# A change to a kernel

A Trainium2 kernel in Tile for eight cores. Each change is traced through the code before it is run; then its result is given, and at the end why.

## The inputs

From the reference program:

~~~python
kernel_name = 'mk_adaln_d1_jaxref_r4_a59ed6'
~~~

The reference program's inputs, by name, type and shape, before any split over the cores:

~~~text
L0_attn_x: bfloat16 [1, 2048, 1024]
L0_attn_A_log: bfloat16 [1024, 16]
L0_attn_D: bfloat16 [1024]
L0_attn_x_proj_w: bfloat16 [64, 1024]
L0_attn_dt_proj_w: bfloat16 [1024, 32]
L0_attn_dt_proj_b: bfloat16 [1024]
L0_ffn_gate_w: bfloat16 [2752, 1024]
L0_ffn_up_w: bfloat16 [2752, 1024]
L0_ffn_down_w: bfloat16 [1024, 2752]
L0_ffn_gate_a: bfloat16 [16, 1024]
L0_ffn_gate_b: bfloat16 [2752, 16]
L0_ffn_up_a: bfloat16 [16, 1024]
L0_ffn_up_b: bfloat16 [2752, 16]
L0_ffn_down_a: bfloat16 [16, 2752]
L0_ffn_down_b: bfloat16 [1024, 16]
L0_c: bfloat16 [1, 1024]
L0_wmod: bfloat16 [1024, 6144]
~~~

## The kernel

This version passes the check below.

~~~python
import concourse.bass as bass
import concourse.tile as tile
from concourse import mybir
from concourse.masks import make_identity
BF = mybir.dt.bfloat16
F32 = mybir.dt.float32
ALU = mybir.AluOpType
ACT = mybir.ActivationFunctionType
AX = mybir.AxisListType
GROUPS = [list(range(8))]
MESH = ("core_a", "core_b", "hbm")
D = 1024
NT = 2048
NS = 16
HO = 344
HS = [128, 128, 88]
EPS = 1e-5
CHUNKS = [512, 512, 512, 256, 256]
DVE_HC = (6, 7, 14, 15)
DVE_HC0 = (0, 1, 2, 3, 6, 7, 8, 9, 12, 13, 14, 15)
def input_shard_spec():
    return {
        "L0_attn_x": (None, MESH, None),
        "L0_attn_A_log": (MESH, None),
        "L0_attn_D": (MESH,),
        "L0_attn_dt_proj_w": (MESH, None),
        "L0_attn_dt_proj_b": (MESH,),
        "L0_ffn_gate_w": (MESH, None),
        "L0_ffn_up_w": (MESH, None),
        "L0_ffn_gate_b": (MESH, None),
        "L0_ffn_up_b": (MESH, None),
        "L0_ffn_down_w": (None, MESH),
        "L0_ffn_down_a": (None, MESH),
    }
def kernel(tc, ins, outs):
    nc = tc.nc
    pid = nc.partition_id()
    x = ins["L0_attn_x"]
    wmod = ins["L0_wmod"]
    out = outs[0]
    cst = tc.tile_pool(name="cst", bufs=1)
    scn = tc.tile_pool(name="scn", bufs=2)
    psp = tc.tile_pool(name="psp", bufs=1, space=bass.MemoryType.PSUM)
    with cst as cst, scn as scn, psp as psp:
        ident = cst.tile([128, 128], BF, name="ident")
        onec = cst.tile([128, 1], BF, name="onec")
        mhalf = cst.tile([128, 1], F32, name="mhalf")
        hn = cst.tile([128, NS, 512], BF, name="hn")
        hTo = cst.tile([128, NT], BF, name="hTo")
        xTo = cst.tile([128, 8, 256], BF, name="xTo")
        dt = cst.tile([128, NT], F32, name="dt")
        Aneg = cst.tile([128, NS], F32, name="Aneg")
        dtb = cst.tile([128, 1], F32, name="dtb")
        gao = cst.tile([128, 1], F32, name="gao")
        sbo = cst.tile([128, 1], F32, name="sbo")
        cbo = cst.tile([128, 1], F32, name="cbo")
        BT = cst.tile([128, 16, NS], BF, name="BT")
        dgD = cst.tile([128, 128], BF, name="dgD")
        gT = cst.tile([128, 8, HO], BF, name="gT")
        uT = cst.tile([128, 8, HO], BF, name="uT")
        dT = cst.tile([128, 3, D], BF, name="dT")
        bc_dram = nc.dram_tensor("bc_dram", [16, 8, 256], BF)
        pro_cm = tc.tile_pool(name="pro", bufs=1)
        pro = pro_cm.__enter__()
        ms_cm = tc.manual_schedule()
        ms_cm.__enter__()
        xn = pro.tile([128, 2, D], BF, name="xn")
        cT = pro.tile([128, 8], BF, name="cT")
        al = pro.tile([128, NS], BF, name="al")
        wm = pro.tile([128, 8, 256], BF, name="wm")
        wx = pro.tile([64, D], BF, name="wx")
        dd = pro.tile([128, 1], BF, name="dd")
        dw = pro.tile([128, 32], BF, name="dw")
        db_ = pro.tile([128, 1], BF, name="db_")
        nc.sync.dma_start(out=xn[:, 0, :], in_=x[0, 0:128, :])
        nc.scalar.dma_start(out=xn[:, 1, :], in_=x[0, 128:256, :])
        nc.sync.dma_start(out=cT[:], in_=ins["L0_c"][0, :].rearrange("(p k) -> p k", p=128))
        nc.scalar.dma_start(out=al[:], in_=ins["L0_attn_A_log"][:, :])
        nc.sync.dma_start(out=wx[:], in_=ins["L0_attn_x_proj_w"][:, :])
        nc.sync.dma_start(out=wm[:], in_=wmod[:, bass.ds(pid * 256, 256)].rearrange("(p k) c -> p k c", p=128))
        nc.sync.dma_start(out=dw[:], in_=ins["L0_attn_dt_proj_w"][:, :])
        nc.sync.dma_start(out=db_[:], in_=ins["L0_attn_dt_proj_b"][:].rearrange("(p o) -> p o", o=1))
        nc.sync.dma_start(out=dd[:], in_=ins["L0_attn_D"][:].rearrange("(p o) -> p o", o=1))
        p = {"raw": [], "la": []}
        p["gub"] = pro.tile([128, 2, 3, 112], BF, name="gub")
        nc.gpsimd.memset(p["gub"][:], 0.0)
        for nm in ("gate", "up"):
            t = pro.tile([128, 3, D], BF, name="raw_" + nm)
            nc.gpsimd.memset(t[64:128, 2, :], 0.0)
            p["raw"].append(t)
        def raw_load(j):
            nm = ("gate", "up")[j]
            t = p["raw"][j]
            src = ins[f"L0_ffn_{nm}_w"]
            if j == 1:
                nc.vector.memset(t[0:1, :, 0:1], 0.0)
            for h in range(3):
                if j == 0 and h == 1:
                    return
                nc.sync.dma_start(out=t[:HS[h], h], in_=src[128 * h:128 * h + HS[h], :])
        def raw_rest():
            t = p["raw"][0]
            src = ins["L0_ffn_gate_w"]
            nc.vector.memset(t[0:1, 1:3, 0:1], 0.0)
            for h in range(1, 3):
                nc.sync.dma_start(out=t[:HS[h], h], in_=src[128 * h:128 * h + HS[h], :])
        def lora_load(j):
            nm = ("gate", "up")[j]
            src = ins[f"L0_ffn_{nm}_b"]
            nc.sync.dma_start(out=p["gub"][:, j, 0:2, 96:112], in_=src[0:256, :].rearrange("(k p) r -> p k r", p=128))
            nc.sync.dma_start(out=p["gub"][0:88, j, 2, 96:112], in_=src[256:344, :])
            nc.sync.dma_start(out=p["raw"][j][96:112, 2, :], in_=ins[f"L0_ffn_{nm}_a"][:, :])
        lora_load(0)
        wg = pro.tile([128, 4, 8, 128], BF, name="wg")
        nc.sync.dma_start(out=wg[:, 0], in_=wmod[:, bass.ds(pid * 128 + 2048, 128)].rearrange("(p k) c -> p k c", p=128))
        raw_load(0)
        lora_load(1)
        make_identity(nc, ident[:])
        nc.vector.memset(onec[:], 1.0 / 1024)
        nc.vector.memset(mhalf[:], -0.5)
        warm = pro.tile([128, 512], BF, name="warm")
        nc.vector.memset(warm[:], 0.0)
        junk = psp.tile([128, 512], F32, name="junk", tag="z", bufs=1)
        def spin(n):
            for _ in range(n):
                nc.tensor.matmul(junk[:], warm[:, 0:128], warm[:], start=True, stop=True, skip_group_check=True)
        spin(10)
        def lora_t():
            for j in range(2):
                nc.gpsimd.tensor_copy(p["gub"][0:88, j, 2, 0:88], ident[0:88, 0:88])
            tail = p["tail"] = pro.tile([112, 2, HO], BF, name="tail")
            bp = psp.tile([112, 2, 3, 128], BF, name="bpp", tag="sm")
            for j in range(2):
                for k in range(3):
                    m = HS[k]
                    nc.tensor.transpose(bp[:, j, k, :m], p["gub"][:m, j, k, :], ident[:m, :m])
            for j in range(2):
                nc.scalar.copy(tail[:, j, :], bp[:, j].rearrange("p k t -> p (k t)")[:, :HO])
        def w_in(j, k):
            wp = psp.tile([128, 512], F32, name="wp", tag="gu", bufs=3)
            r = p["raw"][j]
            d = slice(128 * k, 128 * k + 128)
            nc.tensor.matmul(wp[:, :HO], r[0:112, 2, d], p["tail"][:, j, :], start=True, stop=False, skip_group_check=True)
            for h in range(2):
                nc.tensor.matmul(wp[:, 128 * h:128 * h + 128], r[:, h, d], ident[:], start=False, stop=(h == 1), skip_group_check=True)
            p["w", j, k] = wp
        def w_in2(j, k):
            nc.scalar.copy((gT, uT)[j][:, k, :], p["w", j, k][:, :HO])
        xh = pro.tile([128, 2, D], BF, name="xh")
        xhT = pro.tile([128, 8, 256], BF, name="xhT")
        th = pro.tile([128, 8], F32, name="th")
        sc = pro.tile([128, 8], BF, name="sc")
        epst = pro.tile([128, 1], F32, name="epst")
        sqd = pro.tile([128, 1], F32, name="sqd")
        nc.vector.memset(epst[:], EPS)
        nc.scalar.activation(sqd[:], epst[:], ACT.Tanh)
        nc.scalar.activation(th[:], cT[:], ACT.Tanh, scale=0.5)
        nc.scalar.activation(Aneg[:], al[:], ACT.Exp)
        nc.scalar.activation(sqd[:], epst[:], ACT.Sqrt)
        mv = pro.tile([128, 2, 2], F32, name="mv")
        rs = pro.tile([128, 2], F32, name="rs")
        for a in range(2):
            st = pro.tile([128, 2, 6], F32, name="st", tag="st", bufs=2)
            for q in range(2):
                nc.vector.bn_stats(st[:, q, :], xn[:, a, 512 * q:512 * q + 512])
            nc.vector.bn_aggr(mv[:, a], st[:])
            nc.scalar.activation(rs[:, a:a + 1], mv[:, a, 1:2], ACT.Sqrt, bias=epst[:])
        nc.vector.tensor_scalar(th[:], th[:], 0.5, 0.5, ALU.mult, ALU.add)
        nc.vector.tensor_tensor(sc[:], th[:], cT[:], ALU.mult)
        for a in range(2):
            nc.vector.reciprocal(rs[:, a:a + 1], rs[:, a:a + 1])
            nc.vector.tensor_scalar(xh[:, a, :], xn[:, a, :], mv[:, a, 0:1], rs[:, a:a + 1], ALU.subtract, ALU.mult)
        wxT = pro.tile([128, 8, 64], BF, name="wxT")
        wxp = psp.tile([128, 8, 64], BF, name="wxp", tag="gu", bufs=3)
        for k in range(8):
            nc.tensor.transpose(wxp[:, k, :], wx[:, 128 * k:128 * k + 128], ident[0:64, 0:64])
        nc.scalar.copy(wxT[:], wxp[:])
        hps = [psp.tile([128, 4, 2, 128], BF, name="hp", tag="gu", bufs=3) for _ in range(2)]
        mp = psp.tile([128, 2], F32, name="mp", tag="sm")
        for a in range(2):
            for k in range(8):
                nc.tensor.transpose(hps[k // 4][:, k % 4, a, :], xh[:, a, 128 * k:128 * k + 128], ident[:])
            if a == 0:
                for j in range(2):
                    for k in range(8):
                        nc.tensor.matmul(mp[:, j:j + 1], wm[:, k, 128 * j:128 * j + 128], sc[:, k:k + 1], start=(k == 0), stop=(k == 7))
        ms = pro.tile([128, 2], F32, name="ms")
        nc.vector.tensor_copy(ms[:], mp[:])
        raw_rest()
        mg = pro.tile([128, 8, 2], F32, name="mg")
        with tc.collective(replica_groups=GROUPS, shared_outs=[mg[:]], sems=1) as cc:
            inc = cc.remote_dma_broadcast_einops(mg[:], ms[:], remote_sem=cc.sems[0], repeat="R p f -> S p R f")
            cc.wait_inc(cc.sems[0], inc, acquire=[mg[:]])
        for k2 in range(4):
            dst = xhT[:, 2 * k2:2 * k2 + 2, :]
            src = hps[k2 // 2][:, 2 * (k2 % 2):2 * (k2 % 2) + 2].rearrange("p k a t -> p k (a t)")
            if k2 % 2 == 0:
                nc.vector.tensor_copy(dst, src)
            else:
                nc.scalar.copy(dst, src)
        dwp = psp.tile([32, 128], BF, name="dwp", tag="gu", bufs=3)
        nc.tensor.transpose(dwp[:], dw[:], ident[:])
        dwT = pro.tile([32, 128], BF, name="dwT")
        nc.scalar.copy(dwT[:], dwp[:])
        spin(11)
        mall = mg[:].rearrange("p r j -> p (r j)")
        ca1 = pro.tile([128, 8], F32, name="ca1")
        sab = pro.tile([128, 8], BF, name="sab")
        nc.vector.tensor_copy(sab[:], mall[:, 0:8])
        nc.vector.tensor_scalar(ca1[:], mall[:, 8:16], 1.0, None, ALU.add)
        wxs = pro.tile([128, 8, 64], BF, name="wxs")
        for q in range(2):
            k = slice(4 * q, 4 * q + 4)
            nc.vector.tensor_tensor(wxs[:, k], wxT[:, k], ca1[:, k].rearrange("p k -> p k ()").to_broadcast([128, 4, 64]), ALU.mult)
        xb = psp.tile([64, 1], F32, name="xb", tag="sm")
        for k in range(8):
            nc.tensor.matmul(xb[:], wxT[:, k, :], sab[:, k:k + 1], start=(k == 0), stop=(k == 7))
        xpp = psp.tile([64, 256], F32, name="xpp", tag="gu", bufs=3)
        for k in range(8):
            nc.tensor.matmul(xpp[:], wxs[:, k, :], xhT[:, k, :], start=(k == 0), stop=(k == 7))
        xbs = pro.tile([64, 1], F32, name="xbs")
        nc.vector.tensor_copy(xbs[:], xb[:])
        xps = pro.tile([64, 256], BF, name="xps")
        nc.vector.tensor_scalar(xps[:], xpp[:], xbs[:], None, ALU.add)
        raw_load(1)
        spw = pro.tile([128, 1], F32, name="spw")
        nc.scalar.activation(spw[0:64, :], xbs[:], ACT.Softplus)
        xhTo = pro.tile([128, 8, 256], BF, name="xhTo")
        xpd = pro.tile([48, 8, 256], BF, name="xpd")
        with tc.collective(replica_groups=GROUPS, shared_outs=[xhTo[:], xpd[:], bc_dram[:]], sems=3, stream="a") as cc:
            inc0 = cc.remote_dma_broadcast_einops(xhTo[:], xhT[:], remote_sem=cc.sems[2], rearrange="R p S f -> S p R f")
            inc = cc.remote_dma_broadcast_einops(xpd[:], xps[0:48, :], remote_sem=cc.sems[0], repeat="R p f -> S p R f")
            inc2 = cc.remote_dma_broadcast_einops(bc_dram[:], xps[48:64, :], remote_sem=cc.sems[1], repeat="R p f -> S p R f")
            cc.wait_inc(cc.sems[2], inc0, acquire=[xhTo[:]])
            cc.wait_inc(cc.sems[0], inc, acquire=[xpd[:]])
            cc.wait_inc(cc.sems[1], inc2, acquire=[bc_dram[:]])
        nc.gpsimd.tensor_scalar(Aneg[:], Aneg[:], -1.0, None, ALU.mult)
        nc.gpsimd.tensor_copy(dtb[:], db_[:])
        gp_ = psp.tile([128, 1], F32, name="gap", tag="sm")
        for k in range(8):
            nc.tensor.matmul(gp_[:], wg[:, 0, k, :], sc[:, k:k + 1], start=(k == 0), stop=(k == 7))
        lora_t()
        for k in range(0, 2):
            w_in(0, k)
            w_in2(0, k)
        def clamp(dst, src, n, half):
            sg = pro.tile([128, 8], F32, name="sg", tag="sg", bufs=2)
            nc.vector.tensor_scalar(sg[:, :n], src, 0.0, None, ALU.is_ge)
            nc.vector.tensor_scalar(sg[:, :n], sg[:, :n], 2.0 * half, -1.0 * half, ALU.mult, ALU.add)
            ng = pro.tile([128, 8], F32, name="ng", tag="ng", bufs=2)
            nc.vector.tensor_scalar(ng[:, :n], src, -1.0, 0.25, ALU.mult, ALU.max)
            nc.vector.tensor_tensor(dst, src, ng[:, :n], ALU.max)
            nc.vector.tensor_tensor(dst, dst, sg[:, :n], ALU.mult)
        T0 = [sum(CHUNKS[:c]) for c in range(len(CHUNKS))]
        us, uts = {}, {}
        def make_u(c):
            t0, T = T0[c], CHUNKS[c]
            u = scn.tile([128, 512], BF, name="u", tag="u")
            nc.vector.scalar_tensor_tensor(u[:, :T], dt[:, t0:t0 + T], gao[:], hTo[:, t0:t0 + T], ALU.mult, ALU.mult)
            us[c] = u
        def make_ut(c):
            nb = CHUNKS[c] // 128
            utp = psp.tile([128, 4, 128], BF, name="utp", tag="sm")
            for b in range(nb):
                nc.tensor.transpose(utp[:, b, :], us[c][:, 128 * b:128 * b + 128], ident[:])
            ut = scn.tile([128, 4, 128], BF, name="ut", tag="ut")
            (nc.scalar.copy if c else nc.vector.tensor_copy)(ut[:, :nb], utp[:, :nb])
            uts[c] = ut
        gas = pro.tile([128, 1], F32, name="gas")
        nc.vector.tensor_copy(gas[:], gp_[:])
        clamp(gao[:], gas[:], 1, 1.0)
        gaD = pro.tile([128, 1], F32, name="gaD")
        nc.vector.tensor_tensor(gaD[:], gao[:], dd[:], ALU.mult)
        nc.vector.tensor_scalar(dgD[:], ident[:], gaD[:], None, ALU.mult)
        sao = pro.tile([128, 2], F32, name="sao")
        nc.vector.tensor_copy(sao[:, 0:1], mall[:, bass.ds(pid, 1)])
        nc.vector.tensor_scalar(sao[:, 1:2], mall[:, bass.ds(pid + 8, 1)], 1.0, None, ALU.add)
        xf = xhTo[:].rearrange("p r t -> p (r t)")
        def modulate(q):
            nc.vector.tensor_scalar(hTo[:, 512 * q:512 * q + 512], xf[:, 512 * q:512 * q + 512], sao[:, 1:2], sao[:, 0:1], ALU.mult, ALU.add)
        modulate(0)
        xd = xpd[:].rearrange("p r t -> p (r t)")
        dps = [psp.tile([128, 512], F32, name="dp", tag=t_, bufs=3) for t_ in ("b", "b", "b", "gu")]
        for q in range(4):
            nc.tensor.matmul(dps[q][:], dwT[:], xd[0:32, 512 * q:512 * q + 512], start=True, stop=True)
            nc.scalar.activation(dt[:, 512 * q:512 * q + 512], dps[q][:], ACT.Softplus, bias=dtb[:])
        btps = []
        for q in range(2):
            btp = psp.tile([128, 8, NS], BF, name="btp", tag="gu", bufs=3)
            for b in range(8):
                t_ = (8 * q + b) * 128
                nc.tensor.transpose(btp[:, b, :], xd[32:48, t_:t_ + 128], ident[32:48, 32:48])
            btps.append(btp)
        nc.vector.tensor_copy(BT[:, 0:8, :], btps[0][:])
        make_u(0)
        make_ut(0)
        nc.vector.tensor_copy(BT[:, 8:16, :], btps[1][:])
        for q in range(1, 4):
            modulate(q)
        xTp = pro.tile([128, 8, 256], BF, name="xTp")
        xps_ = {}
        def x_tr(k2):
            hp = psp.tile([128, 2, 2, 128], BF, name="hp2", tag="gu", bufs=3)
            for k in range(2):
                for a in range(2):
                    nc.tensor.transpose(hp[:, k, a, :], xn[:, a, 256 * k2 + 128 * k:256 * k2 + 128 * k + 128], ident[:])
            xps_[k2] = hp
        def x_ev(k2):
            nc.scalar.copy(xTp[:, 2 * k2:2 * k2 + 2, :], xps_[k2][:].rearrange("p k a t -> p k (a t)"))
        def x_exchange():
            with tc.collective(replica_groups=GROUPS, shared_outs=[xTo[:]], sems=1, stream="a") as cc:
                inc = cc.remote_dma_broadcast_einops(xTo[:], xTp[:], remote_sem=cc.sems[0], rearrange="R p S f -> S p R f")
                cc.wait_inc(cc.sems[0], inc, acquire=[xTo[:]])
        bcv = bc_dram[:].rearrange("k r t -> k (r t)")
        NCH = len(CHUNKS)
        T0 = [sum(CHUNKS[:c]) for c in range(NCH)]
        events = []
        state = {"ffn": None}
        def at(t, fn):
            events.append((t, len(events), fn))
        def run_until(t):
            while events:
                events.sort(key=lambda e: (e[0], e[1]))
                if events[0][0] > t:
                    return
                events.pop(0)[2]()
        dgs, cts, ans, hcs, zs = {}, {}, {}, {}, {}
        def load_c(c, q):
            t0, T = T0[c], CHUNKS[c]
            ct = scn.tile([128, 4, 512], BF, name="Ct", tag="Ct", bufs=4)
            nc.sync.dma_start(out=ct[:, :, :T], in_=bcv[4 * q:4 * q + 4, t0:t0 + T].rearrange("n t -> () n t").to_broadcast([128, 4, T]))
            cts[c, q] = ct
        def make_dg0(q):
            for b in range(CHUNKS[0] // 128):
                if q == 0:
                    dgs[0, b] = scn.tile([128, NS, 128], BF, name="db", tag="db", bufs=8)
                nc.gpsimd.affine_select(out=dgs[0, b][:, 4 * q:4 * q + 4, :], in_=BT[:, b, 4 * q:4 * q + 4].rearrange("p n -> p n ()").to_broadcast([128, 4, 128]), pattern=[[0, 4], [-1, 128]], base=0, channel_multiplier=1, compare_op=ALU.is_equal, fill=0.0)
        def make_dg(c, b):
            db = scn.tile([128, NS, 128], BF, name="db", tag="db", bufs=8)
            nc.gpsimd.affine_select(out=db[:], in_=BT[:, T0[c] // 128 + b, :].rearrange("p n -> p n ()").to_broadcast([128, NS, 128]), pattern=[[0, NS], [-1, 128]], base=0, channel_multiplier=1, compare_op=ALU.is_equal, fill=0.0)
            dgs[c, b] = db
        def exp_(c, n):
            t0, T = T0[c], CHUNKS[c]
            an = scn.tile([128, 512], F32, name="an", tag="an", bufs=7)
            nc.scalar.activation(an[:, :T], dt[:, t0:t0 + T], ACT.Exp, scale=Aneg[:, n:n + 1])
            ans[c, n] = an
        bps = {}
        def mul_b(c, n):
            nb = CHUNKS[c] // 128
            bp = psp.tile([128, 512], F32, name="bp", tag="b", bufs=3)
            for b in range(nb):
                nc.tensor.matmul(bp[:, 128 * b:128 * b + 128], uts[c][:, b, :], dgs[c, b][:, n, :], start=True, stop=True, skip_group_check=True)
            bps[c, n] = bp
        def scan_(c, n):
            T = CHUNKS[c]
            init = hn[:, n, CHUNKS[c - 1] - 1:CHUNKS[c - 1]] if c else 0.0
            nc.vector.tensor_tensor_scan(hn[:, n, :T], ans[c, n][:, :T], bps[c, n][:, :T], init, ALU.mult, ALU.add)
        def mul_c(c, n):
            T = CHUNKS[c]
            ct = cts[c, n // 4]
            if n in (DVE_HC if c else DVE_HC0):
                if n % 2:
                    hc = scn.tile([128, 2, 512], BF, name="hcv", tag="hcv", bufs=2)
                    nc.vector.tensor_tensor(hc[:, :, :T], hn[:, n - 1:n + 1, :T], ct[:, n % 4 - 1:n % 4 + 1, :T], ALU.mult)
                    hcs[c, n - 1], hcs[c, n] = hc[:, 0, :T], hc[:, 1, :T]
            else:
                hc = scn.tile([128, 512], BF, name="hc", tag="hc", bufs=6)
                nc.gpsimd.tensor_tensor(hc[:, :T], hn[:, n, :T], ct[:, n % 4, :T], ALU.mult)
                hcs[c, n] = hc[:, :T]
        def sum_z(c, n):
            t0, T = T0[c], CHUNKS[c]
            nb = T // 128
            if n == 0:
                zs[c] = psp.tile([128, 512], F32, name="z", tag="z", bufs=1)
            z = zs[c]
            nc.tensor.matmul(z[:, :T], ident[:], hcs[c, n], start=(n == 0), stop=False, skip_group_check=True)
            if n == NS - 1:
                nc.tensor.matmul(z[:, :T], dgD[:], hTo[:, t0:t0 + T], start=False, stop=False, skip_group_check=True)
                nc.tensor.matmul(z[:, :T], ident[:], xTo[:].rearrange("p r t -> p (r t)")[:, t0:t0 + T], start=False, stop=True, skip_group_check=True)
        def plan_ffn(c, now):
            ffn = state["ffn"]
            T = CHUNKS[c]
            t0 = T0[c]
            nb = T // 128
            f = T / 512
            z = zs[c]
            v = {}
            def stats():
                x1 = ffn.tile([128, 512], BF, name="x1", tag="x1", bufs=3)
                sq = ffn.tile([128, 512], BF, name="sq", tag="sq", bufs=1)
                nc.scalar.copy(x1[:, :T], z[:, :T])
                nc.scalar.activation(sq[:, :T], z[:, :T], ACT.Square)
                sp = psp.tile([128, 4, 2], F32, name="sp", tag="sm")
                for b in range(nb):
                    nc.tensor.matmul(sp[:, b, 0:1], x1[:, 128 * b:128 * b + 128], onec[:], start=True, stop=True, skip_group_check=True)
                    nc.tensor.matmul(sp[:, b, 1:2], sq[:, 128 * b:128 * b + 128], onec[:], start=True, stop=True, skip_group_check=True)
                v["x1"], v["sp"] = x1, sp
            def stats2():
                ss = ffn.tile([128, 4, 2], F32, name="ss", tag="ss", bufs=2)
                nc.vector.tensor_copy(ss[:, :nb], v["sp"][:, :nb])
                sg = ffn.tile([128, 64], F32, name="sg", tag="sg", bufs=2)
                sg = sg[:, :16 * nb].rearrange("p (r b f) -> p r b f", r=8, b=nb)
                with tc.collective(replica_groups=GROUPS, shared_outs=[sg], sems=1, stream="s") as cc:
                    inc = cc.remote_dma_broadcast_einops(sg, ss[:, :nb], remote_sem=cc.sems[0], repeat="R p b f -> S p R b f")
                    cc.wait_inc(cc.sems[0], inc, acquire=[sg])
                v["sg"] = sg
            def norm1():
                sr = ffn.tile([128, 4, 2], F32, name="sr", tag="sr", bufs=1)
                nc.vector.tensor_reduce(sr[:, :nb], v["sg"].rearrange("p r b f -> p b f r"), AX.X, ALU.add)
                m2 = ffn.tile([128, 4], F32, name="m2", tag="m2", bufs=1)
                nc.vector.tensor_tensor(m2[:, :nb], sr[:, :nb, 0], sr[:, :nb, 0], ALU.mult)
                rn = ffn.tile([128, 4], F32, name="rn", tag="rn", bufs=1)
                nc.vector.scalar_tensor_tensor(m2[:, :nb], sr[:, :nb, 1], EPS, m2[:, :nb], ALU.add, ALU.subtract)
                nc.gpsimd.tensor_tensor(rn[:, :nb], m2[:, :nb], mhalf[:].to_broadcast([128, nb]), ALU.pow)
                v["sr"], v["rn"] = sr, rn
            def norm2():
                sr, rn = v["sr"], v["rn"]
                rnb = ffn.tile([128, 2, 4], BF, name="rnb", tag="rnb", bufs=1)
                nc.vector.tensor_copy(rnb[:, 0, :nb], rn[:, :nb])
                nc.vector.scalar_tensor_tensor(rnb[:, 1, :nb], sr[:, :nb, 0], -1.0, rn[:, :nb], ALU.mult, ALU.mult)
                rb = psp.tile([128, 512], F32, name="rb", tag="gu", bufs=3)
                nb_ = psp.tile([128, 512], F32, name="nb", tag="gu", bufs=3)
                for j, ps in enumerate((rb, nb_)):
                    for b in range(nb):
                        nc.tensor.matmul(ps[:, 128 * b:128 * b + 128], rnb[:, j, b:b + 1].to_broadcast([128, 128]), ident[:], start=True, stop=True, skip_group_check=True)
                v["rb"], v["nb"] = rb, nb_
            def norm3():
                h2 = ffn.tile([128, 512], BF, name="h2", tag="h2", bufs=2)
                t1 = ffn.tile([128, 512], F32, name="t1", tag="t1", bufs=1)
                nc.vector.tensor_tensor(t1[:, :T], v["x1"][:, :T], v["rb"][:, :T], ALU.mult)
                nc.vector.tensor_tensor(t1[:, :T], t1[:, :T], v["nb"][:, :T], ALU.add)
                nc.scalar.activation(h2[:, :T], t1[:, :T], ACT.Identity, bias=sbo[:], scale=cbo[:])
                v["h2"] = h2
            def gather():
                ha = ffn.tile([128, 8 * 512], BF, name="ha", tag="ha", bufs=2)
                ha = ha[:, :8 * T].rearrange("p (r t) -> p r t", r=8)
                with tc.collective(replica_groups=GROUPS, shared_outs=[ha], sems=1, stream="h") as cc:
                    inc = cc.remote_dma_broadcast_einops(ha, v["h2"][:, :T], remote_sem=cc.sems[0], repeat="R p f -> S p R f")
                    cc.wait_inc(cc.sems[0], inc, acquire=[ha])
                v["ha"] = ha
                v["hid"] = ffn.tile([128, 3, 512], BF, name="hid", tag="hid", bufs=2)
            def mm(k3, W, key):
                m, c0 = HS[k3], 128 * k3
                ps = psp.tile([128, 512], F32, name="g" + key, tag="gu", bufs=3)
                for k in range(8):
                    nc.tensor.matmul(ps[:m, :T], W[:, k, c0:c0 + m], v["ha"][:, k, :], start=(k == 0), stop=(k == 7))
                v[key, k3] = ps
            def act_g(k3):
                m = HS[k3]
                tn = ffn.tile([128, 512], BF, name="tn", tag="tn", bufs=2)
                nc.scalar.activation(tn[:m, :T], v["g", k3][:m, :T], ACT.Tanh, scale=0.5)
                nc.vector.scalar_tensor_tensor(tn[:m, :T], tn[:m, :T], 1.0, v["g", k3][:m, :T], ALU.add, ALU.mult)
                v["t", k3] = tn
            def act_u(k3):
                m = HS[k3]
                uu = ffn.tile([128, 512], BF, name="uu", tag="uu", bufs=2)
                nc.scalar.copy(uu[:m, :T], v["u", k3][:m, :T])
                nc.vector.tensor_tensor(v["hid"][:m, k3, :T], v["t", k3][:m, :T], uu[:m, :T], ALU.mult)
            def down(b, hh):
                if b == 0 and hh == 0:
                    v["pt"] = ffn.tile([128, 4, D], BF, name="pt", tag="pt", bufs=2)
                dp = psp.tile([128, 512], F32, name="dpp", tag="gu", bufs=3)
                for k3 in range(3):
                    m = HS[k3]
                    nc.tensor.matmul(dp[:], v["hid"][:m, k3, 128 * b:128 * b + 128], dT[:m, k3, 512 * hh:512 * hh + 512], start=(k3 == 0), stop=(k3 == 2))
                v["d", b, hh] = dp
            def evac(b, hh):
                nc.scalar.copy(v["pt"][:, b, 512 * hh:512 * hh + 512], v["d", b, hh][:])
            def resid():
                xp_ = psp.tile([128, 4, 128], BF, name="xr", tag="gu", bufs=3)
                for b in range(nb):
                    nc.tensor.transpose(xp_[:, b, :], v["x1"][:, 128 * b:128 * b + 128], ident[:])
                own = v["pt"][:, :nb, bass.ds(pid * 128, 128)]
                nc.vector.tensor_tensor(own, own, xp_[:, :nb], ALU.add)
            def scatter():
                pt = v["pt"][:, :nb]
                ro = ffn.tile([16, 4, D], BF, name="ro", tag="ro", bufs=1)
                ro = ro[:, :nb]
                with tc.collective(replica_groups=GROUPS, shared_outs=[ro], shared_ins=[pt], sems=1, stream="r") as cc:
                    inc = cc.remote_dma_broadcast_einops(ro, pt, remote_sem=cc.sems[0], reduce="R (S i) b f -> S i b f", op=ALU.add)
                    cc.wait_inc(cc.sems[0], inc, acquire=[ro], acquire_for_writing=[pt])
                v["ro"] = ro
            def spread():
                og = ffn.tile([128, 4, D], BF, name="og", tag="og", bufs=1)
                og = og[:, :nb]
                with tc.collective(replica_groups=GROUPS, shared_outs=[og], sems=1, stream="o") as cc:
                    inc = cc.remote_dma_broadcast_einops(og, v["ro"], remote_sem=cc.sems[0], repeat="R i b f -> S (R i) b f")
                    cc.wait_inc(cc.sems[0], inc, acquire=[og])
                v["og"] = og
            def store():
                nc.sync.dma_start(out=out[0, t0:t0 + T, :].rearrange("(b p) d -> p b d", p=128), in_=v["og"])
            stats()
            at(now + 3.3, stats2)
            at(now + 6.8, norm1)
            at(now + 8.5, norm2)
            at(now + 9.8, norm3)
            at(now + 12.0, gather)
            t = max(now + 14.5 + 2.9 * f, state.get("pe", 0.0))
            q = 2.9 * f
            for k3 in range(3):
                at(t, lambda k3=k3: mm(k3, gT, "g"))
                at(t + q, lambda k3=k3: act_g(k3))
                at(t + q, lambda k3=k3: mm(k3, uT, "u"))
                at(t + 2 * q, lambda k3=k3: act_u(k3))
                t += 2 * q
            t += 1.2
            for b in range(nb):
                for hh in range(2):
                    at(t, lambda b=b, hh=hh: down(b, hh))
                    at(t + 1.2, lambda b=b, hh=hh: evac(b, hh))
                    t += 1.1
            state["pe"] = t
            at(t + 0.5, resid)
            t = max(t + 2.0, state.get("ro", 0.0))
            at(t, scatter)
            t += 2.5 + 5.8 * f
            t = max(t, state.get("og", 0.0))
            at(t, spread)
            state["ro"] = t + 0.1
            t += 2.0 + 2.9 * f
            at(t, store)
            state["og"] = t + 0.1
        def late_loads():
            for j in range(1, 4):
                nc.sync.dma_start(out=wg[:, j], in_=wmod[:, bass.ds(pid * 128 + 2048 + 1024 * j, 128)].rearrange("(p k) c -> p k c", p=128))
            rawd = p["rawd"] = pro.tile([128, 8, HO], BF, name="rawd")
            nc.sync.dma_start(out=rawd[:], in_=ins["L0_ffn_down_w"][:, :].rearrange("(k p) h -> p k h", p=128))
            lda = p["lda"] = pro.tile([16, HO], BF, name="lda")
            nc.sync.dma_start(out=lda[:], in_=ins["L0_ffn_down_a"][:, :])
            ldb = p["ldb"] = pro.tile([128, 8, 16], BF, name="ldb")
            nc.sync.dma_start(out=ldb[:], in_=ins["L0_ffn_down_b"][:, :].rearrange("(k p) r -> p k r", p=128))
        def late_mod():
            lp = psp.tile([128, 3], F32, name="lp", tag="sm")
            for j in range(3):
                for k in range(8):
                    nc.tensor.matmul(lp[:, j:j + 1], wg[:, j + 1, k, :], sc[:, k:k + 1], start=(k == 0), stop=(k == 7))
            p["lp"] = lp
        def late_mod2():
            lms = pro.tile([128, 3], F32, name="lms")
            nc.vector.tensor_copy(lms[:], p["lp"][:])
            nc.vector.tensor_copy(sbo[:], lms[:, 0:1])
            nc.vector.tensor_scalar(cbo[:], lms[:, 1:2], 1.0, None, ALU.add)
            gbo = pro.tile([128, 1], F32, name="gbo")
            clamp(gbo[:], lms[:, 2:3], 1, 0.5)
            gba = p["gba"] = pro.tile([128, 8, 1], F32, name="gba")
            with tc.collective(replica_groups=GROUPS, shared_outs=[gba[:]], sems=1, stream="c") as cc:
                inc = cc.remote_dma_broadcast_einops(gba[:], gbo[:], remote_sem=cc.sems[0], repeat="R p f -> S p R f")
                cc.wait_inc(cc.sems[0], inc, acquire=[gba[:]])
        def late_mod3():
            dgb = p["dgb"] = pro.tile([128, 8, 128], BF, name="dgb")
            for k in range(8):
                nc.vector.tensor_scalar(dgb[:, k, :], ident[:], p["gba"][:, k, :], None, ALU.mult)
            dbT = p["dbT"] = pro.tile([16, 8, 128], BF, name="dbT")
            for q in range(2):
                dbp = psp.tile([16, 4, 128], F32, name="dbp", tag="gu", bufs=3)
                for k in range(4):
                    nc.tensor.matmul(dbp[:, k, :], p["ldb"][:, 4 * q + k, :], dgb[:, 4 * q + k, :], start=True, stop=True, skip_group_check=True)
                nc.scalar.copy(dbT[:, 4 * q:4 * q + 4, :], dbp[:])
        def w_out(h, q):
            m = HS[h]
            wp = psp.tile([128, 512], F32, name="wp2", tag="gu", bufs=3)
            nc.tensor.matmul(wp[:m, :], p["lda"][:, 128 * h:128 * h + m], p["dbT"][:, 4 * q:4 * q + 4, :].rearrange("p k t -> p (k t)"), start=True, stop=False, skip_group_check=True)
            for k in range(4):
                nc.tensor.matmul(wp[:m, 128 * k:128 * k + 128], p["rawd"][:, 4 * q + k, 128 * h:128 * h + m], p["dgb"][:, 4 * q + k, :], start=False, stop=(k == 3), skip_group_check=True)
            p["wd", h, q] = wp
        def w_out2(h, q):
            m = HS[h]
            nc.scalar.copy(dT[:m, h, 512 * q:512 * q + 512], p["wd", h, q][:m, :])
        def plan_prep():
            late_loads()
            units = [(w_in, w_in2, (0, k)) for k in range(2, 8)] + [(w_in, w_in2, (1, k)) for k in range(8)]
            units += [(x_tr, x_ev, (k2,)) for k2 in range(4)]
            t = 0.5
            for f1, f2, args in units:
                at(t, lambda f1=f1, args=args: f1(*args))
                at(t + 1.6, lambda f2=f2, args=args: f2(*args))
                t += 0.8
            at(t + 2.0, x_exchange)
            at(12.0, late_mod)
            at(13.0, late_mod2)
            at(18.0, late_mod3)
            t = 19.0
            for h in range(3):
                for q in range(2):
                    at(t, lambda h=h, q=q: w_out(h, q))
                    at(t + 1.2, lambda h=h, q=q: w_out2(h, q))
                    t += 0.8
        steps = [(c, n) for c in range(NCH) for n in range(NS)]
        LAG = 3
        now = 0.0
        zdone = 0
        def flush_z(upto):
            nonlocal zdone
            while zdone < upto:
                c, n = steps[zdone]
                sum_z(c, n)
                zdone += 1
                if n == NS - 1:
                    if state["ffn"] is None:
                        run_until(25.5)
                        pro_cm.__exit__(None, None, None)
                        ffn_cm = tc.tile_pool(name="ffn", bufs=1, reuse_waits="tile")
                        state["cm"], state["ffn"] = ffn_cm, ffn_cm.__enter__()
                    plan_ffn(c, now)
        def step(g, c, n):
            nonlocal now
            d = (1.25 if c == 0 else 1.75) * CHUNKS[c] / 512
            run_until(now)
            if g in (2, 5):
                make_dg0(2 if g == 2 else 3)
            if c + 1 < NCH:
                nbn = CHUNKS[c + 1] // 128
                if n == 4:
                    make_u(c + 1)
                if n == 6:
                    make_ut(c + 1)
                when = (3, 6, 9, 12) if c else (7, 9, 11, 13)
                if n in when[:nbn]:
                    make_dg(c + 1, when.index(n))
                if n % 4 == 2:
                    load_c(c + 1, n // 4)
            if g + 4 < len(steps):
                exp_(*steps[g + 4])
            flush_z(g + 1 - LAG if n >= LAG or c == 0 else (16 * c if n >= 1 else 16 * c - 2))
            scan_(c, n)
            if g + 2 < len(steps):
                mul_b(*steps[g + 2])
            mul_c(c, n)
            now += d
        make_dg0(0)
        make_dg0(1)
        for q in range(4):
            load_c(0, q)
        plan_prep()
        for g in range(4):
            exp_(*steps[g])
        mul_b(*steps[0])
        mul_b(*steps[1])
        for g, (c, n) in enumerate(steps):
            step(g, c, n)
        flush_z(len(steps))
        run_until(1e9)
        state["cm"].__exit__(None, None, None)
        ms_cm.__exit__(None, None, None)
~~~

## The check

Each version is built for the chip and then run in the instruction-level simulator with its race detector on. The run must end, and the outputs must be finite and agree with the reference within bounds. A version can fail by a data race, a semaphore race, a deadlock, NaN or inf, wrong values, a read of memory that it has not written, or a refusal by the build. The simulator fills memory that was never written with NaN and refuses most reads of bytes that still belong to an earlier tile. Tile gives a tile its slot at its first write; tiles of one tag take their slots in the order in which the code first writes them, while other ready work may be reordered; a deadlock over slots is found when the kernel is built.

## Change 1, to the kernel above

~~~diff
--- before.py
+++ after.py
@@ -390,11 +390,14 @@
                 sq = ffn.tile([128, 512], BF, name="sq", tag="sq", bufs=1)
                 nc.scalar.copy(x1[:, :T], z[:, :T])
                 nc.scalar.activation(sq[:, :T], z[:, :T], ACT.Square)
+                v["x1"], v["sq"] = x1, sq
+            def stats1():
+                x1, sq = v["x1"], v["sq"]
                 sp = psp.tile([128, 4, 2], F32, name="sp", tag="sm")
                 for b in range(nb):
                     nc.tensor.matmul(sp[:, b, 0:1], x1[:, 128 * b:128 * b + 128], onec[:], start=True, stop=True, skip_group_check=True)
                     nc.tensor.matmul(sp[:, b, 1:2], sq[:, 128 * b:128 * b + 128], onec[:], start=True, stop=True, skip_group_check=True)
-                v["x1"], v["sp"] = x1, sp
+                v["sp"] = sp
             def stats2():
                 ss = ffn.tile([128, 4, 2], F32, name="ss", tag="ss", bufs=2)
                 nc.vector.tensor_copy(ss[:, :nb], v["sp"][:, :nb])
@@ -490,8 +493,9 @@
             def store():
                 nc.sync.dma_start(out=out[0, t0:t0 + T, :].rearrange("(b p) d -> p b d", p=128), in_=v["og"])
             stats()
-            at(now + 3.3, stats2)
-            at(now + 6.8, norm1)
+            at(now + 1.7, stats1)
+            at(now + 3.4, stats2)
+            at(now + 6.9, norm1)
             at(now + 8.5, norm2)
             at(now + 9.8, norm3)
             at(now + 12.0, gather)
@@ -571,20 +575,18 @@
             units = [(w_in, w_in2, (0, k)) for k in range(2, 8)] + [(w_in, w_in2, (1, k)) for k in range(8)]
             units += [(x_tr, x_ev, (k2,)) for k2 in range(4)]
             t = 0.5
-            for f1, f2, args in units:
+            wo = [(w_out, w_out2, (h, q)) for h in range(3) for q in range(2)]
+            late = 6.5
+            at(late, late_mod)
+            at(late + 1.0, late_mod2)
+            at(late + 5.0, late_mod3)
+            for f1, f2, args in units[:14] + wo + units[14:]:
+                if f1 is w_out:
+                    t = max(t, late + 6.5)
                 at(t, lambda f1=f1, args=args: f1(*args))
-                at(t + 1.6, lambda f2=f2, args=args: f2(*args))
-                t += 0.8
-            at(t + 2.0, x_exchange)
-            at(12.0, late_mod)
-            at(13.0, late_mod2)
-            at(18.0, late_mod3)
-            t = 19.0
-            for h in range(3):
-                for q in range(2):
-                    at(t, lambda h=h, q=q: w_out(h, q))
-                    at(t + 1.2, lambda h=h, q=q: w_out2(h, q))
-                    t += 0.8
+                at(t + 1.3, lambda f2=f2, args=args: f2(*args))
+                t += 0.75
+            at(t + 1.5, x_exchange)
         steps = [(c, n) for c in range(NCH) for n in range(NS)]
         LAG = 3
         now = 0.0
~~~

### Trace

1. The diff, hunk by hunk.
- Hunk 1 splits `stats`. The ScalarE copies into `x1` and `sq` stay. The matmuls into `sp` (PSUM tag "sm", one slot) move to a new `stats1`, and `v["sq"]` is a new key.
- Hunk 2 schedules `stats1` at now+1.7, `stats2` at now+3.4 and `norm1` at now+6.9.
- Hunk 3 re-times `plan_prep`. `late_mod` moves to 6.5, `late_mod2` to 7.5 and `late_mod3` to 11.5. The six `w_out` units go between the fourteen `w_in` units and the four `x_tr` units. Spacing becomes 0.75, evacuation lag 1.3, and `x_exchange` comes at t + 1.5. Touched, among others: tags "gu" (three slots) and "sm", `lp`, `gba`, `dgb`, `dbT`, `dT`, `xTp`, `xTo`.

2. Names in hunk 1. `stats()` is called directly in `plan_ffn` and sets `v["x1"], v["sq"] = x1, sq`. `stats1` runs from an event at least 1.7 later and reads both. `stats2` reads `v["sp"]`, which `stats1` set 1.7 earlier. `norm3` and `resid` read `v["x1"]`. Each name has its writer first.

3. Can `sq`, with bufs=1, be overwritten before `stats1` reads it? The next `stats` comes a whole chunk later. The shortest chunk takes 16 × 0.875 = 14, far more than 1.7. `x1` has three buffers, and the change does not alter when it is first written.

4. Does the "sm" slot collide between `sp` and `utp`? `make_ut(c + 1)` is emitted at n == 6, and `plan_ffn` for the preceding chunk runs at n == 1. That is five steps: 8.75 for a chunk of 512, or 4.375 for a chunk of 256. `stats2` falls at 3.4, and with steps of 0.875 it is emitted after four steps (3.5), so `sp` has had its last reader before `utp` is written. The last chunk has no `make_ut`. No crossing here.

5. "sm" again: `lp` against `utp` in chunk 0. There d = 1.25, so now = 6.25 at g=5 and 7.5 at g=6. Both `late_mod` (6.5) and `late_mod2` (7.5, not greater than now) are run by `run_until(now)` at g=6. `make_ut(1)` follows later in that same step. 1.25 and 7.5 are exact in binary, so the comparison is not fragile. `lp` is read before `utp` takes the slot.

6. "gu" slots. The units start at 0.5, 1.25, 2.0, 2.75 and are evacuated at 1.8, 2.55, 3.3, 4.05. Before the start at 2.0 the first has been evacuated, so at most two are live. At 11.5 `late_mod3` finds only the last `w_in`, started at 10.25 and evacuated at 11.55; its two `dbp` tiles are copied at once. The first `w_out` comes at 13.0. Three slots suffice.

7. Do the late loads precede their readers? `late_loads()` is called first in `plan_prep`, so `wg[:, 1..3]`, `rawd`, `lda` and `ldb` have their DMAs emitted before `late_mod` and `late_mod3`. `gba` is acquired at 7.5, before `late_mod3` at 11.5. `dbT` and `dgb` are written at 11.5 and `w_out` starts at 13.0. These orders hold.

8. Now the end of the list. Fourteen `w_in` units from 0.5 at 0.75 leave t = 11.0. The first `w_out` makes it `max(t, late + 6.5)` = 13.0, and six of them carry it to 17.5. The four `x_tr` start at 17.5, 18.25, 19.0 and 19.75, with `x_ev` at 18.8, 19.55, 20.3 and 21.05, and t ends at 20.5. So `at(t + 1.5, x_exchange)` is 22.0. Before, it was 0.5 + 18 × 0.8 + 2.0 = 16.9.

9. Who needs `xTo`, and when? It is a "cst" tile, and its only writer is the collective in `x_exchange`. Its reader is the last matmul of `sum_z(c, n)` at n == 15: `ident[:], xTo[:].rearrange("p r t -> p (r t)")[:, t0:t0 + T]`. Is the writer emitted before the reader of chunk 0?
- g=15: c = 0, so `flush_z(13)`.
- g=16: c=1, n=0, now = 16 × 1.25 = 20.0, so `flush_z(16*1-2)` = 14.
- g=17: c=1, n=1, now = 20.0 + 1.75 = 21.75, so `flush_z(16)`, which emits `sum_z(0, 14)` and `sum_z(0, 15)`.

10. At g=17 the step opens with `run_until(21.75)`. The last `x_ev` (21.05) has run, but `x_exchange` at 22.0 satisfies `events[0][0] > t` and stays queued. `flush_z(16)` then emits `sum_z(0, 15)`, which reads `xTo[:, 0:512]`. Could the `run_until(25.5)` rescue it? In `flush_z` it stands after `sum_z(c, n)`, inside `if n == NS - 1`, so it emits `x_exchange` after the reading matmul. Dependencies are tracked from the order of the code, and a read traced before the first write has no producer to wait for. The matmul therefore reads bytes that nothing wrote. This is no race on timing: every core runs the same Python order.

11. Remaining places. `pro` closes after `run_until(25.5)`, and by then every event using `p` (the latest is 22.0) is out. Later chunks read `xTo` after it is written. The collectives are emitted in the same order on all cores; `late_mod2` still precedes `x_exchange`.

12. Weighing. The slot, name and late-weight questions close. The one fault is certain on every schedule: `xTo` is read by chunk 0's residual matmul 0.25 of planned time before its exchange is emitted. If the read were let through, NaN from unwritten SBUF would spread through z, the norms and the output, but the read itself comes first. The forecast is a failure by a read of unwritten memory, with NaN as the nearest alternative.

Verdict before the run: it reads memory that it has not written, or goes out of bounds (chance of passing: 4 in 100).

### Result

The version read memory that it had not written, or went out of bounds.

~~~text
concourse.bass_interp.WorkerFailure: Worker process crashed during simulation: 1 (exit code 1), 2 (exit code 1), 3 (exit code 1), 4 (exit code 1), 5 (exit code 1), 6 (exit code 1), 7 (exit code 1), 8 (exit code 1)
Worker 1 raised RuntimeError: Attempt to read data for sbuf tensor xTo_115 (id: 11) accessed memory that's uninitialized
(The other workers' errors are in this exception's `raised`, and on stderr.)
~~~

## Trying a fix

Steps 8 to 10 found this fault: `xTo_115` (id 11), named by worker 1, is `xTo`, read by `sum_z(0, 15)` before the queued `x_exchange` is emitted. This repair places the exchange after the last `x_ev` (21.05) and by 21.75; its own `at` line suffices.

~~~diff
--- before.py
+++ after.py
@@ -587,5 +587,5 @@
                 at(t + 1.3, lambda f2=f2, args=args: f2(*args))
                 t += 0.75
-            at(t + 1.5, x_exchange)
+            at(t + 0.75, x_exchange)
         steps = [(c, n) for c in range(NCH) for n in range(NS)]
         LAG = 3
~~~

With t = 20.5 the exchange falls at 21.25, after the last `x_ev` at 21.05 has filled `xTp`. `run_until(21.75)` at g=17 emits both before `flush_z(16)`, so `sum_z(0, 15)` waits for the acquired `xTo`. The sums are exact in binary. No tile is added, and `w_out` keeps its place. The remaining risk is a hidden fault where the `ffn` pool takes over the bytes of `xTp` soon after the send; the usual release waits should cover it. Chance of passing: 90 in 100.

The patched version passed the check.

The pass confirms that emitting the exchange before its reader cures the fault; the patched version was not run on a chip. The exchange now follows the last `x_ev` by 0.2 planned, not 0.95. It is emitted in the same step as its reader, before it. Of the times in the try, 21.25 and 21.75 are exact in binary but 19.75 + 1.3 = 21.05 is not; the order does not turn on that, because the gap is 0.2. Running `run_until(25.5)` for chunk 0 before its final `sum_z` is another place to mend, untested here.

## Why change 1 failed

The deciding order comes from the code: the read is emitted before any write of `xTo`, so the tracked dependencies give it no producer.

In the passing kernel the exchange was planned at 0.5 + 18 × 0.8 + 2.0 = 16.9 and emitted at g=14, three steps before the same read.

A chip would be harmed as well: chunk 0's residual would add whatever SBUF held (not run).

The trace in hindsight. Steps 8 to 10 decided it, and they hold.

Step 3 is false in "The next `stats` comes a whole chunk later": between chunks 3 and 4 the gap runs from g=65 to the end of the loop, 15 × 0.875 = 13.125, not 14. It is still far above 1.7, so the closure holds.

Step 11 is false in "every event using `p` (the latest is 22.0)": `x_exchange` uses `xTp`, not `p`. The latest event using `p` is the last `w_out2`, 16.75 + 1.3 = 18.05; 22.0 is the latest that touches the `pro` pool.

The first result settles the doubt between a refused read and NaN. The patched version passed, so the check found no second fault behind the first.

To carry over. When a re-timing moves an event that writes bytes which a later read needs, compare its planned time with the `run_until` calls that stand before that reader in the code. A catch-up `run_until` that stands after the reader cannot supply the write.
